# A change to a kernel

A Trainium2 kernel in raw Bass. Each change is traced through the code before it is run; then its result is given, and at the end why.

## The inputs

The reference program's inputs, by name, type and shape:

~~~text
x: float32 [8, 192, 64, 64]
L0_conv_w1: float32 [24, 192]
L0_conv_b1: float32 [24]
L0_conv_a1: float32 [1]
L0_conv_w2: float32 [24, 192]
L0_conv_b2: float32 [24]
L0_conv_a2: float32 [1]
L0_conv_wa: float32 [192, 192]
L0_conv_ba: float32 [192]
L0_conv_aa: float32 [1]
L1_conv_m0: float32 [192, 3, 1]
L1_conv_m1: float32 [192, 3, 3]
L1_conv_m2: float32 [192, 3, 3]
L1_conv_m3: float32 [192, 1, 3]
L1_conv_b0: float32 [192, 3, 1]
L1_conv_b1: float32 [192, 3, 1]
L1_conv_b2: float32 [192, 3, 1]
L1_conv_b3: float32 [192, 1, 1]
L1_conv_f0: float32 [192, 3, 1]
L1_conv_f1: float32 [192, 3, 1]
L1_conv_f2: float32 [192, 3, 1]
~~~

## The kernel

This version passes the check below. Parts that the changes do not touch are left out, as marked.

~~~python
from contextlib import ExitStack
import concourse.bass as bass
from concourse import mybir
ALU = mybir.AluOpType
ACT = mybir.ActivationFunctionType
F32 = mybir.dt.float32
F16 = mybir.dt.float16
AX_X = mybir.AxisListType.X
B, C, HW = 8, 192, 64 * 64
CR = C // 8
P = 128
HALF = C // 2
N = 512
BLOCKS = HW // N
NT = N // P
MT = HW // P
PAIRS = MT // 2
# ... lines 18 to 25 left out
START = 1
QK = BLOCKS
VB = PAIRS
BANKS = QK + VB
PW = P + C
COL_A, COL_AA, COL_M, COL_X, COL_H = range(5)
NCOLS = 5
STACK_DMAS = 5
CONST_DMAS = 9
UC = 16
UNITS = C // UC
PER_H = UNITS // 2
HID = 3
HC = 1024
# ... lines 40 to 49 stand in the diff
M0, M1, M2, M3 = 0, 3, 12, 21
M1C, M2C, M3C = 24, 27, 30
M0R, M1R, M2R = 31, 32, 35
NM = 38
# ... lines 54 to 73 left out
def tile(kind, i):
    return FIRST_TILE + 2 * ((min(SPOT[kind, i], len(USES) - 2) + 1) % 3)
def tile_user(kind, i):
    n = SPOT[kind, i]
    return USES[n - 1] if n == len(USES) - 1 else USES[n - 3] if n >= 3 else None
# ... lines 79 to 84 stand in the diff
    with ExitStack() as ctx:
        def sb(name, shape, dt=F32):
            return ctx.enter_context(nc.sbuf_tensor(name, shape, dt))
        def sem(name):
            return ctx.enter_context(nc.semaphore(name))
        xp = sb("xp", [HALF + 1, 2, HW])
        kst = sb("kst", [P, HW], F16)
        qst = sb("qst", [P, HW], F16)
# ... lines 93 to 99 left out
        eye_sb = sb("eye_sb", [P, P])
        eye16 = sb("eye16", [P, P], F16)
        stats1 = sb("stats1", [HALF, 2, BLOCKS, 6])
        stats2 = sb("stats2", [HALF, 2, BLOCKS, 6])
# ... lines 104 to 120 left out
        mx = sb("mx", [P, NT])
        negm = sb("negm", [P, NT])
        rest = sb("rest", [P, NT])
# ... lines 124 to 134 stand in the diff
        scl = sb("scl", [P, UNITS])
        shifted = sb("shifted", [P, 4, UNITS])
        biases = sb("biases", [P, 2, 4, UNITS])
        rowscale = sb("rowscale", [P, UNITS])
# ... lines 139 to 155 stand in the diff
        place = [0]
        second = th2.rearrange("p s d n -> p (s d n)")
        def setup_area(*shape):
# ... lines 159 to 165 left out
        msp, sp_abs, sp_e, sp_u, sp_l = (setup_area(UNITS, NM) for _ in range(5))
        bra = setup_area(UNITS, NB)
        coef, u1, u2, c1, c2 = (setup_area(UNITS, HID) for _ in range(5))
# ... lines 169 to 176 stand in the diff
        set_act = sem("set_act")
        set_gp = sem("set_gp")
# ... lines 179 to 194 left out
        v_done = sem("v_done")
# ... lines 196 to 206 left out
        out_norm = sem("out_norm")
        out_turn = sem("out_turn")
        xr_in = [sem(f"xr_in{s}") for s in range(2)]
        x2_ready = sem("x2_ready")
        x2_stat = sem("x2_stat")
        x2_stored = [sem(f"x2_stored{s}") for s in range(2)]
        x4_in = [sem(f"x4_in{s}") for s in range(X4R)]
        t0_ready = sem("t0_ready")
        side_in = [sem(f"side_in{s}") for s in range(T0R)]
# ... lines 216 to 221 left out
        h3_mm = sem("h3_mm")
        lu_ready = sem("lu_ready")
# ... lines 224 to 230 stand in the diff
        res_ready = sem("res_ready")
        stored = [sem(f"stored{s}") for s in range(XR)]
        def settle(eng):
            eng.wait_ge(consts_in, CONST_DMAS * 16)
# ... lines 235 to 240 left out
        def _(sp):
            for h in range(2):
                sp.dma_start(xp[0:HALF, h, :], x_rows[h * HALF:(h + 1) * HALF, :]).then_inc(x_in[h], 16)
            for dst, src in ((msp, mraw), (gates[:, :, :], fraw), (g6_sb[:, :], g6), (w_raw[:, :, :], wall),
                             (cols_sb[:, :], cols), (eye_sb[:, :], eye), (diag_sb, diag), (bra, braw),
                             (sel_sb[:, :, :], sel)):
# ... lines 247 to 255 stand in the diff
                                 x2d[bass.ds(row + v // 2 * UC, UC), col:col + HC].unsqueeze(0)
# ... lines 257 to 285 stand in the diff
                    sp.wait_ge(max_rows, pj(BLOCKS, j + 1))
                    sp.dma_start(qst[CR:CR + 3, j * N:(j + 1) * N].rearrange("r (t n) -> r t n", t=NT),
# ... lines 288 to 321 stand in the diff
                sp.wait_ge(proj_mm, b * BANKS + BANKS)
                for h in range(2):
                    sp.dma_start(xp[0:HALF, h, :], x_rows[bass.ds(row_next + h * HALF, HALF), :]
                                 ).then_inc(x_in[h], 16)
                for i in range(2):
                    sp.wait_ge(stacks_in[i], b * STACK_DMAS * 16 + STACK_DMAS * 16)
                for j in range(BLOCKS):
                    if j >= 2:
# ... lines 330 to 338 stand in the diff
                                     mrows[:, :]).then_inc(max_in, 16)
                    if j >= 1:
                        store_x2(b, row, j - 1)
            phase_a(None, None, True)
            phase_b(0, 0, C, None)
            with sp.Fori(0, B - 1) as l:
                row = sp.compute_val(l * C)
                phase_a(l, row, True)
                phase_b(sp.compute_val(l + 1), sp.compute_val(l * C + C), sp.compute_val((l + 2) % B * C), l)
            phase_a(B - 1, (B - 1) * C, False)
# ... lines 349 to 358 stand in the diff
            pool.memset(w1[:, :, :], 0.0)
            pool.memset(w2[:, :, :], 0.0)
            pool.memset(w3[:, :, :], 0.0)
            pool.memset(v_sb[:, :, C:VW], 1.0).then_inc(set_gp, 1)
# ... lines 363 to 375 left out
            def coefficients():
# ... lines 377 to 398 left out
                for i in range(HID):
                    setup(pool.tensor_tensor(coef[:, :, i], msp[:, :, M1C + i], gates[:, :, F0O], ALU.mult))
# ... lines 401 to 418 stand in the diff
                        pool.wait_ge(x2_stored[n // 4], l * 64 + 64)
                    ready = pool.compute_val(pj(BANKS, n + 1))
                    settle(pool)
                    pool.wait_ge(val_ready, ready)
                    pool.tensor_copy(parts, p_val[:, n % 2, :]).then_inc(qk_hi, 1)
                def values(v):
# ... lines 425 to 427 left out
                    pool.wait_ge(val_ready, ready)
                    pool.tensor_copy(v_sb[:, 2 * v:2 * v + 2, 0:C], vals).then_inc(v_hi, 1)
# ... lines 430 to 450 stand in the diff
                    for v in range(V_LEAD):
                        values(v)
                for s in range(SLOTS + 6):
# ... lines 454 to 470 stand in the diff
            act.wait_ge(consts_in, CONST_DMAS * 16)
            act.activation(gates[:, :, :], gates[:, :, :], ACT.Tanh).then_inc(set_act, 1)
            act.wait_ge(set_step, 1)
            act.activation(sp_e, sp_abs, ACT.Exp, scale=-1.0).then_inc(set_act, 1)
# ... lines 475 to 478 left out
                act.activation(gstd[:, :], gvar[:, :], ACT.Sqrt).then_inc(gn1_std, 1)
# ... lines 480 to 491 stand in the diff
                sc = ps[:, 2 * (q % 2):2 * (q % 2) + 2, :]
                act.wait_ge(scored, pairs + (q + 1))
                if q >= 4:
                    act.wait_ge(summed, pairs + (q - 3))
                act.activation(e_hi[:, q % 4, :].rearrange("p (k n) -> p k n", k=2), sc, ACT.Exp)
                if q >= 2:
                    act.wait_ge(lo_ready, pairs + (q - 1))
                act.activation(e_32[:, q % 2, :].rearrange("p (k n) -> p k n", k=2), sc,
                               ACT.Exp).then_inc(full_ready, 1)
# ... lines 501 to 517 stand in the diff
                    w = N if n < QK else 2 * C
# ... lines 519 to 523 left out
                def first_tanh(i):
                    v, d = i // 2, i % 2
                    u = v // 2
                    if d == 0:
                        act.wait_ge(x4_in[v % X4R], l * (HALVES // X4R) * 32 + 32 * (v // X4R + 1))
                        if v >= T0R:
                            act.wait_ge(h1_mm, l * SLOTS + 2 * (v - T0R) + 2)
                    for lo, hi in ((0, 48), (64, 112)) if v < SPLIT else ((0, P),):
                        ins = act.activation(t0[lo:hi, v % T0R, d, :], x4[lo:hi, v % X4R, :], ACT.Tanh,
                                             bias=biases[lo:hi, d, 0, u:u + 1], scale=scl[lo:hi, u:u + 1])
                    ins.then_inc(t0_ready, 1)
                def tanh(kind, c, dst, layer, before, after):
                    u, d, at = c // 4, c % 2, tile(kind, c)
# ... lines 537 to 550 stand in the diff
                if l is not None:
# ... lines 552 to 559 left out
                for s in range(SLOTS + (1 if proj else 6)):
                    if l is not None:
                        if s < SLOTS:
                            if s >= HR1:
                                act.wait_ge(h2_mm, l * SLOTS + s - 1)
                            tanh("h1", s, th1[:, s % HR1, :, :], 1, h1_mm, t1_ready)
                        if 1 <= s <= SLOTS:
                            c = s - 1
                            if c >= HR2:
                                act.wait_ge(h3_mm, l * UNITS + (c - HR2) // 4 + 1)
                            tanh("h2", c, th2[:, c % HR2, :, :], 2, h2_mm, t2_ready)
                        if s + LEAD < SLOTS:
                            first_tanh(s + LEAD)
# ... lines 573 to 585 stand in the diff
                    if l is None:
# ... lines 587 to 613 stand in the diff
            with act.Fori(0, B - 1) as l:
                phase_a(l, True)
# ... lines 616 to 618 left out
        def _(dve):
# ... lines 620 to 647 left out
            def chain(step_sem, base, n, mm, mm_base, std, std_now, stats, m, mean, var, dev, r, a, b):
# ... lines 649 to 655 left out
                bank = 4 if step_sem is gn1_step else 6
# ... lines 657 to 730 left out
            def rows_out(g, bank, first):
                dve.wait_ge(max_turn, g + 1)
# ... lines 733 to 759 stand in the diff
                def value(n):
                    w, col = (N, COL_A) if n < QK else (2 * C, COL_AA)
# ... lines 762 to 764 left out
                    if n >= QK + 2:
                        dve.wait_ge(v_done, pj(VB, n - 1 - QK))
                    dve.scalar_tensor_tensor(p_val[:, n % 2, 0:w], p_neg[:, n % 2, 0:w], omac[:, col:col + 1],
                                             ps[:, n % 2, 0:w], ALU.mult, ALU.add).then_inc(val_ready, 1)
                def low_part(n):
                    parts = kq[:, n * N:(n + 1) * N]
                    dve.wait_ge(qk_hi, pj(QK, n + 1))
                    dve.scalar_tensor_tensor(parts, parts, cols_sb[:, COL_M:COL_M + 1], p_val[:, n % 2, :],
                                             ALU.mult, ALU.add).then_inc(qk_done, 1)
# ... lines 774 to 777 left out
                def gate(kind, c, t, col, before, after):
                    at = tile(kind, c)
                    dve.wait_ge(before, l * SLOTS + c + 1)
                    dve.scalar_tensor_tensor(t, t, gates[:, c // 4, col:col + 1], ps[:, at:at + 2, :],
                                             ALU.mult, ALU.add).then_inc(after, 1)
                if l is None:
# ... lines 784 to 792 stand in the diff
                    settle(dve)
                    dve.wait_ge(x2_stat, seen)
# ... lines 795 to 804 left out
                    next(chain2)
# ... lines 806 to 818 stand in the diff
                    if proj:
                        g = s - FIRST_AT
                        if 0 <= g < FIRST_GROUPS:
                            dve.wait_ge(max_mm, pj(BLOCKS * MAXES, 2 * g + 2))
                            dve.tensor_reduce(mxp[:, 2 * g // BLOCKS, 2 * g % BLOCKS:2 * g % BLOCKS + 2],
                                              ps[:, 0:2, :], AX_X, ALU.max).then_inc(max_red, 2)
# ... lines 825 to 828 left out
            def phase_b(b, l):
                def low(pairs, q):
                    dve.wait_ge(full_ready, pairs + (q + 1))
                    dve.tensor_tensor(e_lo[:, q % 4, :], e_32[:, q % 2, :], e_hi[:, q % 4, :],
                                      ALU.subtract).then_inc(lo_ready, 1)
                def reduce(base, m, bank):
# ... lines 835 to 870 stand in the diff
                            seen = dve.compute_val(b + 2)
                            settle(dve)
# ... lines 873 to 884 stand in the diff
            phase_a(None, True)
            phase_b(0, None)
# ... lines 887 to 891 left out
        def _(pe):
# ... lines 893 to 911 left out
            def turn_max(g, bank):
# ... lines 913 to 928 stand in the diff
                if user is None:
# ... lines 930 to 935 left out
            def third_layer(l, u):
                at = tile("h3", u)
                gated = pe.compute_val(l * SLOTS + 4 * u + 4)
                reader, read = tile_free(l, "h3", u)
                settle(pe)
# ... lines 941 to 951 stand in the diff
                def bank_free(n):
                    if n >= 2:
                        pe.wait_ge(val_ready, pj(BANKS, n - 1))
                def qk_bank(n):
                    if n == 0:
                        pe.wait_ge(ws_ready, pj(1, 1))
                        if l is not None:
                            pe.wait_ge(full_ready, l * BLOCKS * PAIRS + BLOCKS * PAIRS)
# ... lines 960 to 975 left out
                def first_layer(s):
                    u, v, d, at = s // 4, s // 2, s % 2, tile("h1", s)
# ... lines 978 to 982 left out
                    reader, read = tile_free(l, "h1", s)
# ... lines 984 to 992 left out
                def second_layer(c):
                    u, at = c // 4, tile("h2", c)
                    gated = pe.compute_val(l * SLOTS + c + 1)
                    reader, read = tile_free(l, "h2", c)
                    settle(pe)
                    pe.wait_ge(h1_ready, gated)
                    pe.wait_ge(reader, read)
# ... lines 1000 to 1007 left out
                else:
# ... lines 1009 to 1015 stand in the diff
                        qk_bank(2)
# ... lines 1017 to 1068 left out
            def phase_b(b, l):
                def max_tile(base, q_col, m, bank, evacuated):
                    if m >= 2:
# ... lines 1072 to 1088 stand in the diff
                        if p + 2 < PAIRS or not last:
                            pe.wait_ge(full_ready, pairs + (p + 1))
# ... lines 1091 to 1093 left out
                        pe.wait_ge(lo_ready, pairs + (p + 1))
                        if p == 0 and first:
                            pe.wait_ge(v_done, b * VB + VB)
# ... lines 1097 to 1103 stand in the diff
                        if last and p == 5:
                            averages1(b + 1, 1)
# ... lines 1106 to 1132 left out
                        if not first and p in (12, 13):
                            if p == 12:
# ... lines 1135 to 1146 stand in the diff
            phase_a(None, True)
            phase_b(0, None)
# ... lines 1149 to 1158 left out
    for k, which in enumerate((2, 2, 1, 1)):
# ... lines 1160 to 1191 left out
def kernel(**inputs):
# ... lines 1193 to 1198 left out
    x2d = nc.dram_tensor("x2d", (B * C, HW), F32).ap()
# ... lines 1200 to 1203 left out
~~~

## The check

Each version is built for the chip and then run in the instruction-level simulator with its race detector on. The run must end, and the outputs must be finite and agree with the reference within bounds. A version can fail by a data race, a semaphore race, a deadlock, NaN or inf, wrong values, a read of memory that it has not written, or a refusal by the build. The simulator fills memory that was never written with NaN and refuses most reads of bytes that still belong to an earlier tile. The race detector takes semaphore waits and drains, with what follows from them, as order. Queue order serves between TensorE's matmuls and transposes, except in the row-tile case below; on another engine it does not order a compute instruction's write after an earlier compute instruction's read, whatever the distance. It also counts as data races, when nothing orders them, two engines on one PSUM bank and 32-partition quadrant, reads included; two matmuls from different row tiles of one tiling mode into one bank and quadrant; and two Pool instructions in which different Q7 cores both read or both write the same 16 partitions, the cores being counted from each operand's start partition. A wait on an engine's compute instruction covers its earlier compute instructions. Most reads of SBUF or PSUM bytes last written under another tensor's name are refused, padding included.

## Change 1, to the kernel above

~~~diff
--- before.py
+++ after.py
@@ -40,10 +40,12 @@
 HALVES = 2 * UNITS
 SLOTS = 4 * UNITS
 CHUNKS = 4
-X4R, T0R, HR1, HR2, XR = 3, 3, 2, 6, 4
+X4R, T0R, HR1, HR2, XR, LUR = 3, 3, 2, 5, 4, 6
 LEAD = 4
-SPLIT = 2
+SPLIT = 1
+LATER = 6
 V_LEAD = 6
+PLACE = (0, 2, 1, 3, 4, 6, 5, 7)
 FIRST_TILE = 2
 FIRST_AT = 22
 FIRST_GROUPS = MAXES // 2
@@ -79,6 +81,10 @@
 def max_tiles(p, first):
     per, begin = (4, 3) if first else (PER_STEP, 0)
     return list(range(max(per * (p - begin), 0), min(max(per * (p - begin + 1), 0), MAXES)))
+def own_banks(g):
+    return 4 + 2 * (g % 2)
+def out_bank(j, h):
+    return own_banks(j + 1) + 1 - h
 def program(nc, x, wall, cols, g6, sel, eye, diag, mraw, fraw, braw, x2d, out):
     x_rows = x.rearrange("b c h w -> (b c) (h w)")
     out_rows = out.rearrange("b c h w -> (b c) (h w)")
@@ -124,11 +130,10 @@
         mparts = sb("mparts", [P, 3, NT], F16)
         mrows = sb("mrows", [3 * NT, P], F16)
         rden = sb("rden", [P, NT])
-        warm = sb("warm", [P, 1])
         w1 = sb("w1", [P, UNITS, 64])
         w1s = sb("w1s", [P, UNITS, 64])
         w2 = sb("w2", [P, UNITS, 64])
-        w3 = sb("w3", [P, UNITS, 5 * UC])
+        w3 = sb("w3", [P, UNITS, 2 * UC])
         gates = sb("gates", [P, UNITS, NF])
         k3 = sb("k3", [P, 4, UNITS])
         kc = sb("kc", [P, 2, 4, UNITS])
@@ -139,17 +144,16 @@
         shared = sb("shared", [P, 4 * N])
         xr = shared[0:HALF, :].rearrange("p (s h n) -> p s h n", s=2, h=2)
         kq = shared[:, :].bitcast(F16)
-        o_sb = sb("o_sb", [P, 2, NT, C])
-        p_neg = sb("p_neg", [P, 2, N])
-        p_val = sb("p_val", [P, 2, N])
+        o_sb = sb("o_sb", [P, NT, C])
         th1 = sb("th1", [P, HR1, 2, N])
         th2 = sb("th2", [P, HR2, 2, N])
-        lu = sb("lu", [P, 2, 2, N])
+        lu = sb("lu", [P, LUR, 2, N])
+        p_neg, p_val = lu[:, LUR - 2, :, :], lu[:, LUR - 1, :, :]
         lu_sign = sb("lu_sign", [P, N])
         res = sb("res", [P, XR, N])
-        arena = sb("arena", [P, (X4R + 2 * T0R) * HC])
-        x4 = arena[:, 0:X4R * HC].rearrange("p (s n) -> p s n", s=X4R)
-        t0 = arena[:, X4R * HC:(X4R + 2 * T0R) * HC].rearrange("p (s d n) -> p s d n", s=T0R, d=2)
+        x4 = sb("x4", [P, X4R, HC])
+        arena = sb("arena", [P, 2 * T0R * HC])
+        t0 = arena.rearrange("p (s d n) -> p s d n", s=T0R, d=2)
         e_hi = arena[:, 0:4 * N].bitcast(F16).rearrange("p (s n) -> p s n", s=4)
         e_lo = arena[:, 4 * N:8 * N].bitcast(F16).rearrange("p (s n) -> p s n", s=4)
         e_32 = arena[:, 8 * N:12 * N].rearrange("p (s n) -> p s n", s=2)
@@ -169,8 +173,6 @@
         prod = setup_area(UNITS)
         diag_sb = setup_area(4, UC)
         ps = ctx.enter_context(nc.psum_tensor("ps", [P, 8, N], F32))
-        def own_banks(g):
-            return 4 + 2 * (g % 2)
         consts_in = sem("consts_in")
         set_step = sem("set_step")
         coef_step = sem("coef_step")
@@ -224,7 +226,8 @@
         sum_ready = sem("sum_ready")
         sign_ready = sem("sign_ready")
         signed_ready = sem("signed_ready")
-        sig_ready = sem("sig_ready")
+        half_ready = sem("half_ready")
+        twice_ready = sem("twice_ready")
         dif_ready = sem("dif_ready")
         size_ready = sem("size_ready")
         res_in = [sem(f"res_in{s}") for s in range(XR)]
@@ -247,9 +250,9 @@
                 sp.dma_start(dst, src).then_inc(consts_in, 16)
             def store_x2(b, row, j):
                 sp.wait_ge(x2_stat, b * 2 * BLOCKS + 2 * j + 2)
-                sp.dma_start(x2d[bass.ds(row, C), j * N:(j + 1) * N].rearrange("(h p) n -> p h n", h=2),
+                sp.dma_start(x2d[bass.ds(row, C), PLACE[j] * N:(PLACE[j] + 1) * N].rearrange("(h p) n -> p h n", h=2),
                              xr[:, j % 2, :, :]).then_inc(x2_stored[j % 2], 16)
-            def load_x4(l, row, v):
+            def load_x4(row, v):
                 for a in range(2):
                     col = (v % 2 * 2 + a) * HC
                     sp.dma_start(x4[64 * a:64 * a + 64, v % X4R, :],
@@ -257,29 +260,33 @@
                                  .to_broadcast([4, UC, HC])).then_inc(x4_in[v % X4R], 16)
             def load_side(l, row, v):
                 if v >= SPLIT:
-                    sp.wait_ge(t0_ready, l * SLOTS + 2 * v + 2)
+                    read = sp.compute_val(l * SLOTS + 2 * v + 2)
+                    settle(sp)
+                    sp.wait_ge(t0_ready, read)
                 for a in range(2):
                     col = (v % 2 * 2 + a) * HC
                     sp.dma_start(t0[64 * a + 48:64 * a + 64, v % T0R, :, :],
                                  x2d[bass.ds(row + v // 2 * UC, UC), col:col + HC].unsqueeze(1)
                                  .to_broadcast([UC, 2, HC])).then_inc(side_in[v % T0R], 16)
-            def chunked(dram, row, u):
-                return dram[bass.ds(row + u * UC, UC), :].rearrange("c (k n) -> k c n", n=N)
             def load_res(l, row, u):
-                if u >= XR:
-                    sp.wait_ge(stored[u % XR], l * (UNITS // XR) * 16 + u // XR * 16)
-                sp.dma_start(res[:, u % XR, :], chunked(x2d, row, u)).then_inc(res_in[u % XR], 16)
+                freed = sp.compute_val(l * (UNITS // XR) * 16 + u // XR * 16 + START)
+                settle(sp)
+                sp.wait_ge(stored[u % XR], freed)
+                for g in range(4):
+                    chunks = x2d[bass.ds(row + u * UC, UC), g // 2 * 2 * HC:(g // 2 + 1) * 2 * HC]
+                    sp.dma_start(res[32 * g:32 * g + 32, u % XR, :],
+                                 chunks.rearrange("c (a k n) -> k a c n", a=2, n=N)[g % 2]).then_inc(res_in[u % XR], 16)
             def store(l, row, u):
                 sp.wait_ge(res_ready, l * UNITS + u + 1)
-                sp.dma_start(chunked(out_rows, row, u), res[:, u % XR, :]).then_inc(stored[u % XR], 16)
+                sp.dma_start(out_rows[bass.ds(row + u * UC, UC), :].rearrange("c (k n) -> k c n", n=N), res[:, u % XR, :]).then_inc(stored[u % XR], 16)
             def phase_a(l, row, proj):
                 pj = counter(l)
-                def stack(i, part):
-                    if part == 0:
+                def stack(i, k):
+                    if k == 0:
                         sp.wait_ge(qk_done, pj(QK, 4 * i + 4))
                     w = HW // 2
                     dst, to, first, rows = ((kst, 0, 0, 2), (qst, 2, 2, 2), (kst, 2, 0, 2), (qst, 0, 3, 1),
-                                            (qst, 1, 2, 1))[part]
+                                            (qst, 1, 2, 1))[k]
                     sp.dma_start(dst[to * SUB:(to + rows) * SUB, i * w:(i + 1) * w],
                                  kq[first * SUB:(first + rows) * SUB, i * w:(i + 1) * w]).then_inc(stacks_in[i], 16)
                 def rows_in(j):
@@ -288,34 +295,34 @@
                                  mrows[:, :]).then_inc(max_in, 16)
                 if l is None:
                     for i in range(2):
-                        for part in range(STACK_DMAS):
-                            stack(i, part)
+                        for k in range(STACK_DMAS):
+                            stack(i, k)
                 else:
-                    load_x4(l, row, 0)
-                    load_x4(l, row, 2)
+                    now = UNITS - LATER if proj else UNITS
                     sp.wait_ge(summed, l * BLOCKS * PAIRS + BLOCKS * PAIRS)
                     load_side(l, row, 0)
                     store_x2(l, row, BLOCKS - 1)
                     for s in range(2):
                         sp.wait_ge(x2_stored[s], l * 64 + 64)
-                    load_x4(l, row, 1)
-                    load_side(l, row, 1)
+                    load_x4(row, 1)
                     for v in range(HALVES):
                         if v >= SPLIT:
                             load_side(l, row, v)
                         elif v + X4R < HALVES:
-                            sp.wait_ge(t0_ready, l * SLOTS + 2 * v + 2)
+                            read = sp.compute_val(l * SLOTS + 2 * v + 2)
+                            settle(sp)
+                            sp.wait_ge(t0_ready, read)
                         if v + X4R < HALVES:
-                            load_x4(l, row, v + X4R)
-                        if v >= 8 and v % 2 == 0:
+                            load_x4(row, v + X4R)
+                        if v >= 8 and v % 2 == 0 and v // 2 - 4 < now:
                             store(l, row, v // 2 - 4)
-                        if v % 2 == 1 and v >= 3:
+                        if v % 2 == 1 and v >= 3 and v // 2 - 1 < now:
                             load_res(l, row, v // 2 - 1)
                         if proj and 2 <= v < 2 + 2 * STACK_DMAS:
                             stack((v - 2) // STACK_DMAS, (v - 2) % STACK_DMAS)
                 if proj:
                     rows_in(0)
-                if l is not None:
+                if l is not None and not proj:
                     store(l, row, UNITS - 4)
                     load_res(l, row, UNITS - 1)
             def phase_b(b, row, row_next, l):
@@ -330,9 +337,17 @@
                         sp.wait_ge(x2_stored[j % 2], b * 64 + 16 * (j // 2))
                     sp.dma_start(xr[:, j % 2, :, :], x_rows[bass.ds(row, C), j * N:(j + 1) * N]
                                  .rearrange("(h p) n -> p h n", h=2)).then_inc(xr_in[j % 2], 16)
-                    if l is not None and j == 0:
-                        for u in range(UNITS - 3, UNITS):
-                            store(l, row - C, u)
+                    if l is not None and j < LATER:
+                        load_res(l, row - C, UNITS - LATER + j)
+                    if l is not None and 1 <= j <= LATER:
+                        store(l, row - C, UNITS - LATER + j - 1)
+                    if j == BLOCKS - 1:
+                        if l is not None:
+                            read = sp.compute_val(l * SLOTS + SLOTS)
+                            settle(sp)
+                            sp.wait_ge(t0_ready, read)
+                        for v in (0, 2):
+                            load_x4(row, v)
                     if j + 1 < BLOCKS:
                         sp.wait_ge(max_rows, b * BLOCKS + j + 2)
                         sp.dma_start(qst[CR:CR + 3, (j + 1) * N:(j + 2) * N].rearrange("r (t n) -> r t n", t=NT),
@@ -349,10 +364,10 @@
             for u in range(UNITS - 3, UNITS):
                 store(B - 1, (B - 1) * C, u)
             for s in range(XR):
-                sp.wait_ge(stored[s], B * (UNITS // XR) * 16)
+                sp.wait_ge(stored[s], B * (UNITS // XR) * 16 + START)
         @block.gpsimd
         def _(pool):
-            for counted in (out_norm, out_turn, x2_ready):
+            for counted in (out_norm, out_turn, x2_ready, *stored):
                 pool.sem_inc(counted, START)
             pool.memset(xp[HALF:HALF + 1, 1, :], 1.0).then_inc(set_gp, 1)
             pool.wait_ge(set_gp, 1)
@@ -401,18 +416,40 @@
                     setup(pool.tensor_scalar(coef[:, :, i], coef[:, :, i], cols_sb[:, COL_H:COL_H + 1], None, ALU.mult))
                     setup(pool.tensor_scalar(prod, u1[:, :, i], cols_sb[:, COL_X:COL_X + 1], None, ALU.mult))
                     setup(pool.tensor_tensor(coef[:, :, i], coef[:, :, i], prod, ALU.add))
-                for u in range(UNITS):
-                    for i in range(HID):
-                        pool.tensor_scalar(w1[:, u, i * UC:(i + 1) * UC], diag_sb[:, 0, :], coef[:, u, i:i + 1], None,
-                                           ALU.mult)
-                        pool.tensor_scalar(w2[:, u, i * UC:(i + 1) * UC], diag_sb[:, 1, :],
-                                           msp[:, u, M2C + i:M2C + i + 1], None, ALU.mult)
-                    for half in range(2):
-                        ins = pool.tensor_scalar(w3[:, u, (1 + 2 * half) * UC:(2 + 2 * half) * UC], diag_sb[:, 2 + half, :],
-                                                 msp[:, u, M3C:M3C + 1], None, ALU.mult)
+                def spread(w, n, which, factors):
+                    shape = [P, UNITS, UC]
+                    return pool.tensor_tensor(w[:, :, n * UC:(n + 1) * UC],
+                                              diag_sb[:, which, :].unsqueeze(1).to_broadcast(shape),
+                                              factors.unsqueeze(2).to_broadcast(shape), ALU.mult)
+                for i in range(HID):
+                    spread(w1, i, 0, coef[:, :, i])
+                    spread(w2, i, 1, msp[:, :, M2C + i])
+                for a in range(2):
+                    ins = spread(w3, a, 2 + a, msp[:, :, M3C])
                 ins.then_inc(set_gp, 1)
+            def sums(l, u):
+                pool.wait_ge(lu_ready, l * UNITS + u + 1)
+                if u >= 1:
+                    pool.wait_ge(signed_ready, l * UNITS + u)
+                pool.tensor_tensor(lu_sign[:, :], lu[:, u % LUR, 0, :], lu[:, u % LUR, 1, :], ALU.add
+                                   ).then_inc(sum_ready, 1)
+            def signs(l, u):
+                pool.wait_ge(sign_ready, l * UNITS + u + 1)
+                pool.tensor_tensor(lu[:, u % LUR, 0, :], lu[:, u % LUR, 0, :], lu_sign[:, :], ALU.mult)
+                pool.tensor_tensor(lu[:, u % LUR, 1, :], lu[:, u % LUR, 1, :], lu_sign[:, :], ALU.mult
+                                   ).then_inc(signed_ready, 1)
+            def difference(l, u):
+                pool.wait_ge(half_ready, l * UNITS + u + 1)
+                pool.tensor_tensor(lu[:, u % LUR, 0, :], lu[:, u % LUR, 1, :], lu[:, u % LUR, 0, :], ALU.subtract
+                                   ).then_inc(twice_ready, 1)
+                twice = pool.compute_val(l * UNITS + u + 1)
+                settle(pool)
+                pool.wait_ge(twice_ready, twice)
+                pool.tensor_scalar(lu[:, u % LUR, 0, :], lu[:, u % LUR, 0, :], 0.5, None, ALU.mult
+                                   ).then_inc(dif_ready, 1)
             def phase_a(l, proj):
                 pj = counter(l)
+                now = UNITS - LATER if proj else UNITS
                 def queries(n):
                     parts = kq[:, n * N:(n + 1) * N]
                     if l is not None and n % 4 == 0:
@@ -430,21 +467,6 @@
                     pool.wait_ge(v_hi, pj(VB, v + 1))
                     pool.tensor_tensor(v_sb[:, 2 * v:2 * v + 2, VW:VW + C], vals, v_sb[:, 2 * v:2 * v + 2, 0:C],
                                        ALU.subtract).then_inc(v_done, 1)
-                def sums(u):
-                    pool.wait_ge(lu_ready, l * UNITS + u + 1)
-                    if u >= 1:
-                        pool.wait_ge(signed_ready, l * UNITS + u)
-                    pool.tensor_tensor(lu_sign[:, :], lu[:, u % 2, 0, :], lu[:, u % 2, 1, :], ALU.add
-                                       ).then_inc(sum_ready, 1)
-                def signs(u):
-                    pool.wait_ge(sign_ready, l * UNITS + u + 1)
-                    pool.tensor_tensor(lu[:, u % 2, 0, :], lu[:, u % 2, 0, :], lu_sign[:, :], ALU.mult)
-                    pool.tensor_tensor(lu[:, u % 2, 1, :], lu[:, u % 2, 1, :], lu_sign[:, :], ALU.mult
-                                       ).then_inc(signed_ready, 1)
-                def difference(u):
-                    pool.wait_ge(sig_ready, l * UNITS + u + 1)
-                    pool.tensor_tensor(lu[:, u % 2, 0, :], lu[:, u % 2, 1, :], lu[:, u % 2, 0, :], ALU.subtract
-                                       ).then_inc(dif_ready, 1)
                 if proj:
                     for n in range(QK):
                         queries(n)
@@ -454,17 +476,23 @@
                     if proj and s + V_LEAD < VB:
                         values(s + V_LEAD)
                     u = (s - 5) // 4
-                    if l is not None and 0 <= u < UNITS:
+                    if l is not None and 0 <= u < now:
                         if (s - 5) % 4 == 0:
-                            sums(u)
+                            sums(l, u)
                         if (s - 5) % 4 == 1:
-                            signs(u)
+                            signs(l, u)
                         if (s - 5) % 4 == 2:
-                            difference(u)
+                            difference(l, u)
+            def phase_b(l):
+                for u in range(UNITS - LATER, UNITS):
+                    sums(l, u)
+                    signs(l, u)
+                    difference(l, u)
             phase_a(None, True)
             coefficients()
-            with pool.Fori(0, B - 1) as b:
-                phase_a(b, True)
+            with pool.Fori(0, B - 1) as l:
+                phase_a(l, True)
+                phase_b(l)
             phase_a(B - 1, False)
         @block.scalar
         def _(act):
@@ -480,12 +508,12 @@
             def deviation2(l):
                 act.wait_ge(gn2_step, l * GN2_STEPS + 6)
                 act.activation(gstd2[:, :], gvar2[:, :], ACT.Sqrt).then_inc(gn2_std, 1)
-            def normalise(b, j, slot):
+            def normalise(b, j):
                 act.wait_ge(den_ready, b * BLOCKS + j + 1)
                 act.wait_ge(out_turn, b * 2 * BLOCKS + 2 * j + START)
                 for t in range(NT):
-                    ins = act.activation(o_sb[:, slot, t, :],
-                                         ps[:, own_banks(slot) + t // 2, (t % 2) * 256:(t % 2) * 256 + C],
+                    ins = act.activation(o_sb[:, t, :],
+                                         ps[:, own_banks(j) + t // 2, (t % 2) * 256:(t % 2) * 256 + C],
                                          ACT.Copy, scale=rden[:, t:t + 1])
                 ins.then_inc(out_norm, 1)
             def exps(pairs, q):
@@ -501,17 +529,9 @@
             def sign(l, u):
                 act.wait_ge(sum_ready, l * UNITS + u + 1)
                 act.activation(lu_sign[:, :], lu_sign[:, :], ACT.Sign).then_inc(sign_ready, 1)
-            def sigmoid(l, u):
+            def halves(l, u):
                 act.wait_ge(signed_ready, l * UNITS + u + 1)
-                act.activation(lu[:, u % 2, :, :], lu[:, u % 2, :, :], ACT.Sigmoid, scale=-1.0).then_inc(sig_ready, 1)
-            def logits(l, u):
-                act.wait_ge(h3_mm, l * UNITS + u + 1)
-                if u >= 2:
-                    act.wait_ge(res_ready, l * UNITS + u - 1)
-                for d in range(2):
-                    ins = act.activation(lu[:, u % 2, d, :], ps[:, tile("h3", u) + d, :], ACT.Identity,
-                                         bias=biases[:, d, 3, u:u + 1])
-                ins.then_inc(lu_ready, 1)
+                act.activation(lu[:, u % LUR, :, :], lu[:, u % LUR, :, :], ACT.Tanh, scale=-0.5).then_inc(half_ready, 1)
             def phase_a(l, proj):
                 pj = counter(l)
                 def negative(n):
@@ -537,14 +557,14 @@
                     act.wait_ge(before, l * SLOTS + c + 1)
                     act.activation(dst, ps[:, at:at + 2, :], ACT.Tanh, bias=biases[:, d, layer, u:u + 1]
                                    ).then_inc(after, 1)
+                now = UNITS - LATER if proj else UNITS
                 if l is not None:
-                    normalise(l, BLOCKS - 1, 1)
+                    normalise(l, BLOCKS - 1)
                 if proj:
                     for n in range(3):
                         negative(n)
                 if l is not None:
                     deviation2(l)
-                    act.activation(warm[:, :], rden[:, 0:1], ACT.Sigmoid)
                 if proj:
                     for n in range(3, 5 if l is not None else QK + V_LEAD):
                         negative(n)
@@ -573,13 +593,11 @@
                         if s == SLOTS and proj:
                             exps(pj(BLOCKS * PAIRS, 0), 0)
                         u = (s - 5) // 4
-                        if 0 <= u < UNITS:
-                            if (s - 5) % 4 == 0:
-                                logits(l, u)
+                        if 0 <= u < now:
                             if (s - 5) % 4 == 1:
                                 sign(l, u)
                             if (s - 5) % 4 == 2:
-                                sigmoid(l, u)
+                                halves(l, u)
                     if proj and s + V_LEAD < VB:
                         negative(QK + s + V_LEAD)
                 if proj:
@@ -587,27 +605,20 @@
                         exps(0, 0)
                     exps(pj(BLOCKS * PAIRS, 0), 1)
             def phase_b(b, l):
-                def body(before, parity, first, final):
-                    pairs = act.compute_val(b * BLOCKS * PAIRS + before * PAIRS)
+                for j in range(BLOCKS):
+                    pairs = act.compute_val(b * BLOCKS * PAIRS)
                     for p in range(PAIRS):
-                        if p == 0 and not first:
-                            normalise(b, before, 1 - parity)
-                        if p + 2 < PAIRS or not final:
-                            exps(pairs, (0 if first else PAIRS) + p + 2)
-                        if first and l is not None:
-                            if p == 1:
-                                logits(l, UNITS - 1)
-                            if p == 3:
-                                sign(l, UNITS - 1)
-                            if p == 5:
-                                sigmoid(l, UNITS - 1)
-                        if final and p == 5:
+                        if p == 0 and j > 0:
+                            normalise(b, j - 1)
+                        if p + 2 < PAIRS or j + 1 < BLOCKS:
+                            exps(pairs, j * PAIRS + p + 2)
+                        if l is not None and j < LATER:
+                            if p == 4:
+                                sign(l, UNITS - LATER + j)
+                            if p == 7:
+                                halves(l, UNITS - LATER + j)
+                        if j + 1 == BLOCKS and p == 5:
                             deviation1(b + 1)
-                body(0, 0, True, False)
-                with act.Fori(0, (BLOCKS - 2) // 2) as jj:
-                    body(act.compute_val(jj * 2), 1, False, False)
-                    body(act.compute_val(jj * 2 + 1), 0, False, False)
-                body(BLOCKS - 2, 1, False, True)
             deviation1(0)
             phase_a(None, True)
             phase_b(0, None)
@@ -733,27 +744,39 @@
                 if not first:
                     dve.wait_ge(max_in, g * 16)
                 dve.tensor_copy(mrows[:, :], ps[0:3 * NT, bank, 0:P // 2].bitcast(F16)).then_inc(max_rows, 1)
-            def denominators(b, j, bank):
+            def denominators(b, j):
+                bank = own_banks(j)
                 dve.wait_ge(summed, b * BLOCKS * PAIRS + j * PAIRS + PAIRS)
                 dve.wait_ge(out_norm, b * BLOCKS + j + START)
                 sums = ps[:, bank:bank + 2, :].rearrange("p k (t n) -> p k t n", t=2)
                 dve.reciprocal(rden[:, :].rearrange("p (k t) -> p k t", k=2), sums[:, :, :, C]).then_inc(den_ready, 1)
-            def add_half(b, j, slot, h, bank):
+            def add_half(b, j, h):
+                bank, slot = out_bank(j, h), j % 2
                 if h == 0:
-                    dve.wait_ge(xr_in[slot], b * 64 + (j - slot) * 8 + 16)
+                    dve.wait_ge(xr_in[slot], b * 64 + j // 2 * 16 + 16)
                 dve.wait_ge(out_turn, b * 2 * BLOCKS + 2 * j + h + 1 + START)
                 xs = xr[:, slot, h, :]
                 dve.tensor_tensor(xs, ps[0:HALF, bank, :], xs, ALU.add).then_inc(x2_ready, 1)
                 dve.wait_ge(x2_ready, b * 2 * BLOCKS + 2 * j + h + 1 + START)
-                dve.bn_stats(stats2[:, h, bass.ds(j, 1), :].rearrange("p a n -> p (a n)"), xs).then_inc(x2_stat, 1)
+                dve.bn_stats(stats2[:, h, j, :], xs).then_inc(x2_stat, 1)
+            def logits(l, u, last):
+                dve.wait_ge(h3_mm, l * UNITS + u + 1)
+                if u >= LUR:
+                    dve.wait_ge(res_ready, l * UNITS + u - LUR + 1)
+                elif u == LUR - 2 and not last:
+                    dve.wait_ge(v_done, l * VB + (VB + VB))
+                for d in range(2):
+                    ins = dve.tensor_scalar(lu[:, u % LUR, d, :], ps[:, tile("h3", u) + d, :],
+                                            biases[:, d, 3, u:u + 1], None, ALU.add)
+                ins.then_inc(lu_ready, 1)
             def result(l, u):
+                half = lu[:, u % LUR, 0, :]
                 dve.wait_ge(dif_ready, l * UNITS + u + 1)
-                dve.scalar_tensor_tensor(lu[:, u % 2, 0, :], lu[:, u % 2, 0, :], -1.0, lu[:, u % 2, 0, :],
-                                         ALU.mult, ALU.max).then_inc(size_ready, 1)
+                dve.scalar_tensor_tensor(half, half, -1.0, half, ALU.mult, ALU.max).then_inc(size_ready, 1)
                 dve.wait_ge(size_ready, l * UNITS + u + 1)
-                dve.wait_ge(res_in[u % XR], l * (UNITS // XR) * 16 + (u // XR + 1) * 16)
-                dve.scalar_tensor_tensor(res[:, u % XR, :], lu[:, u % 2, 0, :], 1e-6, res[:, u % XR, :], ALU.max,
-                                         ALU.add).then_inc(res_ready, 1)
+                dve.wait_ge(res_in[u % XR], (l * (UNITS // XR) + (u // XR + 1)) * 4 * 16)
+                dve.scalar_tensor_tensor(res[:, u % XR, :], half, 1e-6, res[:, u % XR, :], ALU.max, ALU.add
+                                         ).then_inc(res_ready, 1)
             def phase_a(l, proj):
                 pj = counter(l)
                 chain2 = gn2(l) if l is not None else None
@@ -784,9 +807,9 @@
                     for n in range(QK + V_LEAD):
                         query(n)
                 else:
-                    denominators(l, BLOCKS - 1, own_banks(1))
-                    add_half(l, BLOCKS - 1, 1, 0, 5)
-                    add_half(l, BLOCKS - 1, 1, 1, 4)
+                    denominators(l, BLOCKS - 1)
+                    add_half(l, BLOCKS - 1, 0)
+                    add_half(l, BLOCKS - 1, 1)
                     if proj:
                         query(0)
                     seen = dve.compute_val(l * 2 * BLOCKS + 2 * BLOCKS)
@@ -806,13 +829,16 @@
                     if proj:
                         for n in range(4, QK + V_LEAD):
                             query(n)
+                now = UNITS - LATER if proj else UNITS
                 for s in range(SLOTS + (1 if proj else 5)):
                     if l is not None:
                         if s < SLOTS:
                             gate("h1", s, th1[:, s % HR1, :, :], F1O, t1_ready, h1_ready)
                         if 1 <= s <= SLOTS:
                             gate("h2", s - 1, th2[:, (s - 1) % HR2, :, :], F2O, t2_ready, h2_ready)
-                        if s >= 8 and s % 4 == 0 and (s < SLOTS or not proj):
+                        if s >= 5 and s % 4 == 1:
+                            logits(l, (s - 5) // 4, not proj)
+                        if s >= 8 and s % 4 == 0 and s // 4 - 2 < now:
                             result(l, s // 4 - 2)
                     if proj and s + V_LEAD < VB:
                         value(QK + s + V_LEAD)
@@ -835,36 +861,37 @@
                     dve.wait_ge(max_mm, base + (m + 1))
                     dve.tensor_reduce(mxp[:, m // BLOCKS, m % BLOCKS:m % BLOCKS + 1], ps[:, bank + m % 2, :],
                                       AX_X, ALU.max).then_inc(max_red, 1)
-                def body(before, parity, first, last):
-                    j = before + (0 if first else 1)
+                low(dve.compute_val(b * BLOCKS * PAIRS), 0)
+                for j in range(BLOCKS):
+                    first, last = j == 0, j + 1 == BLOCKS
                     pairs = dve.compute_val(b * BLOCKS * PAIRS + j * PAIRS)
                     maxes = dve.compute_val(b * BLOCKS * MAXES + j * MAXES + MAXES)
                     nxt = dve.compute_val(b * BLOCKS + j + 1)
-                    col = dve.compute_val(j * N)
-                    free = own_banks(1 - parity)
+                    free = own_banks(j + 1)
                     chain1 = gn1(dve.compute_val(b + 1)) if last else None
                     for p in range(PAIRS):
                         if p == 0 and not first:
-                            denominators(b, before, free)
+                            denominators(b, j - 1)
                         if p == 12 and not last:
                             rows_out(nxt, free, False)
                         if p + 1 < PAIRS or not last:
                             low(pairs, p + 1)
+                        if first and l is not None and p == 1:
+                            logits(l, UNITS - 1, False)
                         if not last:
                             for m in max_tiles(p, first):
                                 reduce(maxes, m, free)
                             if p == 11:
                                 split_max(nxt, maxes)
                         if not first and p in (13, 14):
-                            add_half(b, before, 1 - parity, p - 13, free + 1 - (p - 13))
-                        if first and l is not None and p in (1, 9):
-                            result(l, UNITS - 2 + p // 9)
+                            add_half(b, j - 1, p - 13)
+                        if l is not None and j < LATER and p == 10:
+                            result(l, UNITS - LATER + j)
                         if p in ((0, 1) if last else (14, 15)):
                             h = p % 2
                             if first:
                                 dve.wait_ge(x_in[h], b * 16 + 32)
-                            ins = dve.bn_stats(stats1[:, h, bass.ds(j, 1), :].rearrange("p a n -> p (a n)"),
-                                               xp[0:HALF, h, bass.ds(col, N)])
+                            ins = dve.bn_stats(stats1[:, h, j, :], xp[0:HALF, h, j * N:(j + 1) * N])
                             if last and h == 1:
                                 ins.then_inc(x_stat, 1)
                         if last and p == 2:
@@ -873,12 +900,6 @@
                             dve.wait_ge(x_stat, seen)
                         if last and p in (2, 4, 6, 8, 10):
                             next(chain1)
-                low(dve.compute_val(b * BLOCKS * PAIRS), 0)
-                body(0, 0, True, False)
-                with dve.Fori(0, (BLOCKS - 2) // 2) as jj:
-                    body(dve.compute_val(jj * 2), 1, False, False)
-                    body(dve.compute_val(jj * 2 + 1), 0, False, False)
-                body(BLOCKS - 2, 1, False, True)
             dve.wait_ge(x_stat, 1)
             for _ in gn1(0):
                 pass
@@ -913,16 +934,16 @@
                 pe.wait_ge(max_step, g * MAX_STEPS + MAX_STEPS)
                 pe.transpose(ps[0:3 * NT, bank, 0:P // 2].bitcast(F16), mparts[:, :, :]
                              .rearrange("p r t -> p (r t)"), eye16[:, :]).then_inc(max_turn, 1)
-            def turn_out(slot, h, bank):
+            def turn_out(j, h):
                 for t in range(NT):
-                    ins = pe.transpose(ps[0:HALF, bank, t * P:(t + 1) * P],
-                                       o_sb[:, slot, t, h * HALF:(h + 1) * HALF], eye_sb[:, :])
+                    ins = pe.transpose(ps[0:HALF, out_bank(j, h), t * P:(t + 1) * P],
+                                       o_sb[:, t, h * HALF:(h + 1) * HALF], eye_sb[:, :])
                 ins.then_inc(out_turn, 1)
             def scores(q_col, q):
                 for i in range(2):
                     m = (2 * q + i) % MT
                     ins = pe.matmul(ps[:, 2 * (q % 2) + i, :], kst[:, m * P:(m + 1) * P],
-                                    qst[:, bass.ds(q_col, N)], start=True, stop=True)
+                                    qst[:, q_col:q_col + N], start=True, stop=True)
                 ins.then_inc(scored, 1)
             def tile_free(l, kind, i):
                 user = tile_user(kind, i)
@@ -941,11 +962,9 @@
                 pe.wait_ge(h2_ready, gated)
                 pe.wait_ge(reader, read)
                 for d in range(2):
-                    for k in range(2):
-                        for h in range(2):
-                            c = 4 * u + 2 * h + d
-                            ins = pe.matmul(ps[64 * h:64 * h + 64, at + d, :], w3[:, u, (1 - k) * UC:(5 - k) * UC],
-                                            th2[:, c % HR2, k, :], start=(k == 0), stop=(k == 1))
+                    for g in range(4):
+                        ins = pe.matmul(ps[32 * g:32 * g + 32, at + d, :], w3[:, u, :],
+                                        th2[:, (4 * u + g // 2 * 2 + d) % HR2, g % 2, :], start=True, stop=True)
                 ins.then_inc(h3_mm, 1)
             def phase_a(l, proj):
                 pj = counter(l)
@@ -1009,7 +1028,7 @@
                     pe.wait_ge(out_norm, l * BLOCKS + BLOCKS + START)
                     pe.wait_ge(x2_ready, l * 2 * BLOCKS + 2 * BLOCKS - 2 + START)
                     for h in range(2):
-                        turn_out(1, h, 5 - h)
+                        turn_out(BLOCKS - 1, h)
                     if proj:
                         qk_bank(0)
                         qk_bank(1)
@@ -1072,17 +1091,16 @@
                         pe.wait_ge(max_red, base + (m - 1))
                     elif evacuated is not None:
                         pe.wait_ge(out_norm, evacuated + START)
-                    pe.matmul(ps[:, bank + m % 2, :], qst[:, bass.ds(q_col + (m // BLOCKS) * P, P)],
+                    pe.matmul(ps[:, bank + m % 2, :], qst[:, q_col + m // BLOCKS * P:q_col + (m // BLOCKS + 1) * P],
                               kst[:, (m % BLOCKS) * N:(m % BLOCKS + 1) * N], start=True, stop=True
                               ).then_inc(max_mm, 1)
-                def body(before, parity, first, last):
-                    j = before + (0 if first else 1)
+                for j in range(BLOCKS):
+                    first, last = j == 0, j + 1 == BLOCKS
                     pairs = pe.compute_val(b * BLOCKS * PAIRS + j * PAIRS)
                     maxes = pe.compute_val(b * BLOCKS * MAXES + j * MAXES + MAXES)
                     blocks = pe.compute_val(b * BLOCKS + j)
-                    q_col = pe.compute_val(j * N)
-                    q_next = pe.compute_val(j * N + N)
-                    mine, free = own_banks(parity), own_banks(1 - parity)
+                    q_col, q_next = j * N, j * N + N
+                    mine, free = own_banks(j), own_banks(j + 1)
                     for p in range(PAIRS):
                         if p == 12 and not last:
                             turn_max(blocks + 1, free)
@@ -1097,7 +1115,7 @@
                             if l is not None:
                                 pe.wait_ge(h2_ready, l * SLOTS + SLOTS - 1)
                         if p == 0 and not first:
-                            pe.wait_ge(x2_ready, b * 2 * BLOCKS + 2 * before + START)
+                            pe.wait_ge(x2_ready, b * 2 * BLOCKS + 2 * (j - 1) + START)
                         if last and p == 3:
                             pe.wait_ge(out_norm, blocks + START)
                             averages1(b + 1, 0)
@@ -1135,12 +1153,7 @@
                                 pe.wait_ge(out_norm, blocks + START)
                             elif not last:
                                 pe.wait_ge(max_rows, blocks + 2)
-                            turn_out(1 - parity, p - 12, free + 1 - (p - 12))
-                body(0, 0, True, False)
-                with pe.Fori(0, (BLOCKS - 2) // 2) as jj:
-                    body(pe.compute_val(jj * 2), 1, False, False)
-                    body(pe.compute_val(jj * 2 + 1), 0, False, False)
-                body(BLOCKS - 2, 1, False, True)
+                            turn_out(j - 1, p - 12)
             for k in range(2):
                 averages1(0, k)
             shifts(0)
~~~

### Trace

1. The diff, hunk by hunk.
- Constants: HR2 6→5, new LUR=6, SPLIT 2→1, LATER=6, PLACE.
- `own_banks` moves to module level and `out_bank(j, h)` is new (PSUM banks 4-7).
- Buffers: `warm` dropped; `w3` 80→32 columns; `o_sb` one slot; `lu` six slots with `p_neg`/`p_val` in slots 4 and 5; `x4` is its own tensor and `arena` holds only `t0` and `e_*`.
- Semaphores: `sig_ready` becomes `half_ready` and `twice_ready`.
- SP: x2d block order, `load_x4` prefetch, four-part `load_res`, `stored` biased by START, six late units stored in phase_b.
- Pool: broadcast `spread`, `sums/signs/difference` moved, new phase_b.
- ACT: single-slot `normalise`, Sigmoid replaced by Tanh, unrolled phase_b, logits gone.
- DVE: logits added, `denominators`/`add_half` take banks from j, late results.
- PE: `turn_out` banks from `out_bank`, 32-column third layer, unrolled phase_b.

2. Third-layer layout. The old w3 slices `(1 - k) * UC:(5 - k) * UC` put half a, sub-block k at row 64h+32a+16k. The new matmul writes `ps[32 * g:32 * g + 32, ...]` with g=2h+k and a inside, so the row is 64h+32k+16a. Does the output come out permuted? `store_x2` writes block j at `PLACE[j]`, which swaps positions 1,2 and 5,6. `load_res` takes `"c (a k n) -> k a c n"[g % 2]`, so res position 4h+2k+a gets x2d chunk 4h+2a+k, which holds real block 4h+2k+a. `store` writes positions in natural order. It closes. The Trainium skill's TensorE page allows output starts 0/32/64/96; every matmul has K=128, so there is one row tile.

3. `lu` aliasing. Slots 4 and 5 hold p_neg and p_val. Logits(4) at s=21 waits `v_done` at l*16+32. Phase_a(None) gives 16 and phase_a(0) gives 32, so at l=0 all value work is over. Logits(6) waits res_ready l*12+1, given at s=8. Logits(11) waits l*12+6, given at s=28. Is p_val at the next phase_a written over an unfinished result(11)? SP `store(11)` at j=6 waits res_ready 12, then the xr load of j=7 follows, and DVE waits `xr_in` before query(0). Ordered. For p_neg, ACT waits `den_ready` of block 7, which is behind result(10) on DVE.

4. `th2` with five slots. c=5 waits h3_mm 1 and c=9 waits h3_mm 2; slot 4's reader c=4 belongs to unit 1. The count matches the reader. Unit 1 needs gates only through c=7, so no circular need shows in the printed lines.

5. x4 and arena. Prefetch of v=0 and v=2 reads columns 0..2047, x2d places 0..3. At j=6 and j=7 SP has waited x2_stored b*64+48 on both semaphores, so blocks 0..5 have landed. The slots were last read by tanhs counted by `t0_ready` l*SLOTS+SLOTS, which is waited. `e_32` ends at 12N=6144 floats, equal to 2*3*1024. ACT's exps(0) at s=48 follows its wait on h1_mm 48, so t0's last reads are done.

6. res ring. load_res(10) at j=4 needs store(6) at j=1; load_res(11) at j=5 needs store(7) at j=2. `res_in` rises 64 per use and is awaited as `(...)*4*16`. Both close. `stored` starts at 1 by `sem_inc` from Pool, then takes DMA increments; waits of 1, 17, 33 need the start. The skill's DMA page says a DMA semaphore must be 0 at first DMA use. That is a possible refusal, but no printed line shows the check enforcing it.

7. `o_sb` with one slot. `normalise(b, j)` waits `out_turn` at b*16+2j+START, which is both turns of block j-1. The single slot is safe.

8. `out_bank`. For block 7 in phase_a: own_banks(8)+1-h = 5-h, equal to the old `turn_out(1, h, 5 - h)`. In phase_b the old call was `turn_out(1 - parity, p - 12, free + 1 - (p - 12))` with `free = own_banks(1 - parity)`. Old body(0,0,True) is j=0 and body(jj*2, 1) is j=2jj+1, so parity is j%2 and free is own_banks(j+1).
The new call is `turn_out(j - 1, p - 12)`, whose bank is own_banks(j)+1-h. Numbers for j=1: mine=6 and free=4. Old targets were banks 5 then 4; new targets are 7 then 6, which is `mine`. For j=2: mine=4, old targets 7 and 6, new targets 5 and 4. For j=7: mine=6, old 5 and 4, new 7 and 6.

9. Are the `mine` banks live at p=12? The sum matmuls are left out, but `denominators(b, j)` reads own_banks(j) only after `summed` reaches b*128+j*16+16, and `normalise` reads the same banks. `summed` advances by pair, since exps waits `pairs + (q - 3)`. So block j accumulates pairs 0..15 in own_banks(j) while p runs 0..15. At p=12 of j=1, turn_out writes partitions 0..95, all 512 columns of bank 7, over partial sums. At p=13 it does so to bank 6. Those sums are lost.

10. Is there also an unordered access? DVE at j=1, p=13 issues low(14) and then `add_half(b, 0, 0)`, with `dve.tensor_tensor(xs, ps[0:HALF, bank, :], xs, ALU.add)` reading bank 7, partitions 0..95. It waits `out_turn`, so it follows the transpose. PE continues with the sums of pairs 14 and 15 in banks 6 and 7. Its printed waits there are `full_ready` and `lo_ready` at p+1. For p=14, lo_ready 15 is met by low(14), issued before add_half. The next printed PE wait on `x2_ready` is at p==0 of block 2. So PE writes to bank 7, quadrants 0-2, are not ordered with the DVE read. The skill's PSUM page says any two engines on one bank and quadrant at once collide, and the check counts that as a data race. With the old free banks, block j's sums never touched the bank being read.

11. Could lines left out save it? They would have to hold the sums of pairs 14 and 15 behind x2_ready, or place the sums elsewhere. The second contradicts `denominators`. No hunk adds a first-kind wait, and the old code had no need of one. The second half has the same exposure: add_half h=1 at p=14 reads bank 6 while pair 15 accumulates there.

12. Weighing. The riskiest sound changes (lu aliasing, PLACE, x4 prefetch) close. The START bias on a DMA semaphore stays a minor doubt. The fault is out_bank in phase_b: it clobbers the running sums, giving wrong values at the end, and already in the first phase_b, at j=1, it makes DVE read a bank that PE is writing. The race is met during the run, before any output comparison. Forecast: a data race on a PSUM bank.

Verdict before the run: it fails with a data race (chance of passing: 4 in 100).

### Result

The version failed with a data race.

~~~text
PsumBankConflict: PSUM bank conflict (core 0): DVE READ(ps) and the earlier PE WRITE(ps) both use PSUM bank 7, partitions 0-31, and nothing orders them: the earlier instruction is PE instruction #959 and engine DVE is only synchronized with PE instructions through #945.
Prior Instruction I-10454 :  PE Matmult out=[dt.float32@ps_set+3840:[[4096, 128], [1, 193]]] in=[dt.float16@v_sb_set+10036:[[12352, 128], [1, 193]], dt.float16@arena_set+5504:[[12288, 128], [1, 128]]] start_tensor_calc=False stop_tensor_calc=False tile_size=(128, 128) tile_position=(0, 0) 
Current Instruction I-5487 : DVE TensorTensor wait:S[out_turn]>=2 out=[dt.float32@shared_set:[[2048, 96], [1, 512]]] in=[dt.float32@ps_set+3584:[[4096, 96], [1, 512]], dt.float32@shared_set:[[2048, 96], [1, 512]]] op=AluOpType.add  update:S[x2_ready]++1
~~~

## Trying a fix

Steps 8 to 10 found this: `add_half` for block 0 reads bank 7 after `out_turn` 2, while PE #959 accumulates block 1's sums there, DVE knowing PE only through #945. Blocks 0 to 6 must turn into `own_banks(j)`; block 7 keeps banks 5 and 4.

~~~diff
--- before.py
+++ after.py
@@ -85,5 +85,5 @@
     return 4 + 2 * (g % 2)
 def out_bank(j, h):
-    return own_banks(j + 1) + 1 - h
+    return own_banks(j if j + 1 < BLOCKS else j + 1) + 1 - h
 def program(nc, x, wall, cols, g6, sel, eye, diag, mraw, fraw, braw, x2d, out):
     x_rows = x.rearrange("b c h w -> (b c) (h w)")
~~~

During block j, the turn of block j-1 now lands in `own_banks(j - 1)`, the free pair, as before the change; the wait on `x2_ready` at p == 0 protects it from the following block's sums. Block 7 still uses 5 and 4. Writer and reader share the function, so they agree. The remaining risk is a second fault among the `lu` slots, the five-slot `th2` ring or the `stored` bias, which the early race could hide; the printed counts close, so a pass is likelier. Chance of passing: 79 in 100.

The patched version passed the check.

The run confirms that the bank choice was the fault; the patched version was not run on a chip. The patch cures it: blocks 0 to 6 turn into the pair that the running sums leave alone, with no wait added. It gives up no overlap and no part of the change. Since `turn_out` and `add_half` both call `out_bank`, one line mends both. The change's other hunks were only run together.

## Why change 1 failed

The rule, stated by the check and by the Trainium skill's PSUM page, is that two engines may not be unordered on one bank and quadrant. Before the change the turns of block j-1 used its own pair, which block j's sums did not enter, and the `x2_ready` wait at p == 0 kept the following block's sums out. A chip would be harmed: the skill describes `PSUM_COLLISION` with wrong reads, and the transposes destroy the sums in any timing.

The trace in hindsight. The forecast of a PSUM race was right; steps 8 to 10 decided it. Step 10 names the wrong pairs in "PE continues with the sums of pairs 14 and 15". The `v_sb` offset 10036 is 26 rows of 386, so the reported write is key tile 26, in pair 13, and the awaited first turn precedes it. Pair 15 is ordered after that read: PE waits there for `lo_ready` at `pairs + 16`, which `low(15)` raises on DVE at p=14, after the first `add_half` at p=13, and a wait covers the engine's earlier instructions. The sums unordered with the read of bank 7 are those of pairs 13 and 14, so step 11's "would have to hold the sums of pairs 14 and 15" is wrong in the same way. Likewise step 11's "while pair 15 accumulates" omits pair 14. Step 11's lack of a guarding wait leaned on left-out lines; the message confirms it. The patched version's pass also shows that the simulator accepts the START bias on `stored` (step 6) and the `lu`, `th2` and `x4` reuse of steps 3 to 5; on a chip that bias is untested.

To carry over. When a PSUM bank choice is folded into a helper of the block index, evaluate it at each call for the block passed, here j-1, and compare it with the banks still accumulating at that moment. Check the boundary block apart, since here only block 7 kept the shifted index.
